# A change to a kernel

A Trainium2 kernel in Tile for eight cores. Each change is traced through the code before it is run; then its result is given, and at the end why.

## The inputs

From the reference program:

~~~python
kernel_name = 'mk_hybrid_d1_jaxref_r4_8f8ef9'
~~~

The reference program's inputs, by name, type and shape, before any split over the cores:

~~~text
L0_attn_a_x: bfloat16 [8, 1024, 256]
L0_attn_a_wq: bfloat16 [256, 256]
L0_attn_a_wk: bfloat16 [256, 256]
L0_attn_a_wv: bfloat16 [256, 256]
L0_attn_a_wo: bfloat16 [256, 256]
L0_attn_a_wg1: bfloat16 [256, 128]
L0_attn_a_wg2: bfloat16 [128, 256]
L0_attn_a_norm_w: bfloat16 [256]
L0_attn_b_Wq: bfloat16 [256, 256]
L0_attn_b_bq: bfloat16 [256]
L0_attn_b_Wk: bfloat16 [256, 256]
L0_attn_b_bk: bfloat16 [256]
L0_attn_b_Wv: bfloat16 [256, 256]
L0_attn_b_bv: bfloat16 [256]
L0_attn_b_Wo: bfloat16 [256, 256]
L0_attn_b_bo: bfloat16 [256]
L0_ffn_w_gate: bfloat16 [704, 256]
L0_ffn_w_up: bfloat16 [704, 256]
L0_ffn_w_down: bfloat16 [256, 704]
~~~

## The kernel

This version passes the check below.

~~~python
import numpy as np
import ml_dtypes
import concourse.bass as bass
import concourse.tile as tile
from concourse import mybir
from concourse.kernels.custom_comms.mesh import tile_mesh_allgather_device
F32 = mybir.dt.float32
BF = mybir.dt.bfloat16
HF = mybir.dt.float16
I32 = mybir.dt.int32
U16 = mybir.dt.uint16
U8 = mybir.dt.uint8
ALU = mybir.AluOpType
ACT = mybir.ActivationFunctionType
AX = mybir.AxisListType
ALL8 = ("core_a", "core_b", "hbm")
GROUP = [list(range(8))]
NT = 8
EPS = 1e-5
SHIFT = 160.0
PA, PF, PB, TA, TF, TB, TC = 22.0, 25.0, 26.0, 44.0, 40.0, 26.0, 12.0
def input_shard_spec():
    return {
        "L0_attn_a_x": (ALL8, None, None),
        "L0_ffn_w_down": (ALL8, None),
    }
def _tables():
    s = np.arange(128)[:, None]
    t = np.arange(128)[None, :]
    m8 = (s // 8 == t // 8) & (s <= t)
    m16 = (s // 16 == t // 16) & (s % 16 < 8) & (t % 16 >= 8)
    mA = (s // 16 < t // 16)
    masks = np.stack([m8, m16, mA], 1).astype(np.float32)
    masks = np.repeat(masks[:, :, None, :], 2, 2)
    rot = np.zeros((128, 256), np.float32)
    for h in range(8):
        for i in range(16):
            rot[h * 16 + i, h * 32 + i] = 1.0
        for i in range(8):
            rot[h * 16 + 2 * i + 1, h * 32 + 16 + 2 * i] = -1.0
            rot[h * 16 + 2 * i, h * 32 + 16 + 2 * i + 1] = 1.0
    fold = np.zeros((128, 128), np.float32)
    for h in range(4):
        for j in range(16):
            fold[h * 32 + j, h * 32 + j] = 1.0
            fold[h * 32 + 16 + j, h * 32 + j] = 1.0
    inv = (1.0 / np.float32(10000.0) ** (np.arange(0, 16, 2, dtype=np.float32) / np.float32(16))).astype(np.float32)
    ang = np.outer(np.arange(1024, dtype=np.float32), inv).astype(np.float32)
    c, sn = np.cos(ang.astype(np.float64)), np.sin(ang.astype(np.float64))
    tab = np.zeros((128, 1024), np.float32)
    for h in range(4):
        for i in range(16):
            tab[h * 32 + i] = c[:, i // 2]
            tab[h * 32 + 16 + i] = sn[:, i // 2]
    neg = np.float32(-30000.0)
    mkq = np.repeat(np.where(s > t, neg, np.float32(0)).astype(np.float32)[:, None, :], 4, 1).reshape(128, 512)
    mqk = np.repeat(np.where(t > s, neg, np.float32(0)).astype(np.float32)[:, None, :], 4, 1).reshape(128, 512)
    onr = np.zeros((1, 128), np.float32)
    onr[0, 16::32] = 1.0
    aux = (np.ascontiguousarray(mkq), np.ascontiguousarray(mqk), onr)
    return aux, masks, rot, fold, np.eye(128, dtype=np.float32), tab
def kernel(tc, ins, outs):
    nc = tc.nc
    V, S, G, T = nc.vector, nc.scalar, nc.gpsimd, nc.tensor
    out = outs[0]
    aux_np, masks_np, rot_np, fold_np, eye_np, tab_np = _tables()
    import contextlib
    st = contextlib.ExitStack()
    with st:
        cp = st.enter_context(tc.tile_pool(name="const", bufs=1))
        wk = st.enter_context(tc.tile_pool(name="work", bufs=2))
        pp = st.enter_context(tc.tile_pool(name="pp", bufs=5))
        ps = st.enter_context(tc.tile_pool(name="ps", bufs=2, space=bass.MemoryType.PSUM))
        pso = st.enter_context(tc.tile_pool(name="pso", bufs=1, space=bass.MemoryType.PSUM))
        ps3 = st.enter_context(tc.tile_pool(name="ps3", bufs=3, space=bass.MemoryType.PSUM))
        pa = st.enter_context(tc.tile_pool(name="pa", bufs=2, space=bass.MemoryType.PSUM))
        pools = {"a": ps3, "f": ps, "pob": pso}
        def c(shape, dt, name):
            return cp.tile(shape, dt, name=name)
        def mm(name="mm", tag="a"):
            return pools[tag].tile([128, 512], F32, name=name, tag=tag)
        def load(name, shape, src, dt=BF, eng=None):
            t = c(shape, dt, name)
            (eng or nc.sync).dma_start(out=t[:], in_=src)
            return t
        def cast_load(name, arr, dt):
            npdt = {BF: ml_dtypes.bfloat16, HF: np.float16, U8: np.uint8, F32: np.float32}[dt]
            d = nc.inline_tensor(np.ascontiguousarray(arr.astype(npdt)), name="tab_" + name)
            t = c(list(arr.shape), dt, name)
            S.dma_start(out=t[:], in_=d[:])
            return t
        pid_t = nc.sync.partition_id()
        eye = cast_load("eye", eye_np, BF)
        xr = ins["L0_attn_a_x"]
        xall = c([128, NT, 256], BF, "xall")
        xv = xr[0].rearrange("(n p) d -> p n d", p=128)
        nc.sync.dma_start(out=xall[:, 0], in_=xv[:, 0])
        wgu = c([88, 2, 256], BF, "wgu")
        for gi, key in enumerate(("L0_ffn_w_gate", "L0_ffn_w_up")):
            w4 = ins[key][:, :].rearrange("(b q two) k -> q two b k", b=44, two=2)
            for two in range(2):
                nc.sync.dma_start(out=wgu[two * 44:(two + 1) * 44, gi, :], in_=w4[bass.ds(pid_t, 1), two].rearrange("o b k -> (o b) k"))
        wdn = c([32, 704], BF, "wdn")
        nc.sync.dma_start(out=wdn[:], in_=ins["L0_ffn_w_down"][:, :])
        def wload(nm, key, rows):
            return load(nm, [128, rows // 128, ins[key].shape[1]], ins[key][:, :].rearrange("(c p) d -> p c d", p=128))
        wkk = wload("wk", "L0_attn_a_wk", 256)
        wq = wload("wq", "L0_attn_a_wq", 256)
        wv = wload("wv", "L0_attn_a_wv", 256)
        wg1 = wload("wg1", "L0_attn_a_wg1", 256)
        wg2 = load("wg2", [128, 256], ins["L0_attn_a_wg2"][:, :])
        masks = cast_load("masks", masks_np.reshape(128, 3 * 256), U8)
        rot = cast_load("rot", rot_np, HF)
        fold = cast_load("fold", fold_np, HF)
        eyeh = cast_load("eyeh", eye_np, HF)
        mkq = cast_load("mkq", aux_np[0], HF)
        mqk = cast_load("mqk", aux_np[1], HF)
        oncol = cast_load("oncol", np.ascontiguousarray(aux_np[2].T), F32)
        clim = c([128, 1], F32, "clim")
        V.memset(clim[:], 9.7)
        clim2 = c([128, 1], F32, "clim2")
        V.memset(clim2[:], 4.85)
        clim3 = c([128, 1], F32, "clim3")
        V.memset(clim3[:], 9.7 + float(np.log(2.0)))
        tab = cast_load("tab", tab_np, HF)
        ones = c([128, 128], BF, "ones")
        V.memset(ones[:], 1.0)
        ones256 = c([128, 128], BF, "ones256")
        V.memset(ones256[:], 1.0 / 256)
        nhalf = c([128, 1], F32, "nhalf")
        V.memset(nhalf[:], -0.5)
        ln2 = c([128, 1], F32, "ln2")
        V.memset(ln2[:], float(np.log(2.0)))
        nc.sync.dma_start(out=xall[:, 1:NT], in_=xv[:, 1:NT])
        wo = wload("wo", "L0_attn_a_wo", 256)
        nw = load("nw", [128, 2], ins["L0_attn_a_norm_w"][:].rearrange("(c p) -> p c", p=128))
        Wq = wload("Wq", "L0_attn_b_Wq", 256)
        Wk = wload("Wk", "L0_attn_b_Wk", 256)
        Wv = wload("Wv", "L0_attn_b_Wv", 256)
        Wo = wload("Wo", "L0_attn_b_Wo", 256)
        bq = load("bq", [128, 2], ins["L0_attn_b_bq"][:].rearrange("(c p) -> p c", p=128))
        bk = load("bk", [128, 2], ins["L0_attn_b_bk"][:].rearrange("(c p) -> p c", p=128))
        bv = load("bv", [128, 2], ins["L0_attn_b_bv"][:].rearrange("(c p) -> p c", p=128))
        bo = load("bo", [1, 256], ins["L0_attn_b_bo"][:].rearrange("(o d) -> o d", o=1))
        qy = c([88, 704], F32, "qy")
        qM = c([88, 704], F32, "qM")
        def quant_w(src, P, n, nm, dst_fn):
            nb = n // 16
            w3 = src.rearrange("p (b q) -> p b q", q=16)
            am = c([P, nb], F32, nm + "am")
            V.tensor_reduce(am[:], w3, AX.X, ALU.max, apply_absolute_value=True)
            sc = c([P, nb], F32, nm + "sc")
            V.tensor_scalar(sc[:], am[:], 1.0 / 6.0, 1e-12, ALU.mult, ALU.max)
            rc = c([P, nb], F32, nm + "rc")
            V.reciprocal(rc[:], sc[:])
            yield
            y = qy[0:P, 0:n]
            y3 = y.rearrange("p (b q) -> p b q", q=16)
            V.tensor_tensor(y3, w3, rc[:].unsqueeze(2).to_broadcast([P, nb, 16]), ALU.mult)
            M = qM[0:P, 0:n]
            V.tensor_scalar(M.bitcast(I32), y.bitcast(I32), 0x7F800000, None, ALU.bitwise_and)
            V.tensor_scalar(M, M, 1.0, 1.5 * 2.0 ** 22, ALU.max, ALU.mult)
            yield
            V.scalar_tensor_tensor(y, y, 1.0 - 2.0 ** -21, M, ALU.mult, ALU.add)
            V.tensor_tensor(y, y, M, ALU.subtract)
            yield
            dst_fn(y3, sc)
        shard = c([128, 544], BF, "shard")
        G.memset(shard[:, 352:544], 0.0)
        wguq = c([88, 2, 256], BF, "wguq")
        wdq = c([32, 704], BF, "wdq")
        wff = c([128, 8, 544], BF, "wff")
        woc = c([128, 2, 257], BF, "woc")
        G.memset(woc[:, :, 256:257], 1.0)
        wg = c([128, 2, 256], BF, "wg")
        WqT = c([128, 2, 512], HF, "WqT")
        WkT = c([128, 2, 512], HF, "WkT")
        WvT = c([128, 2, 256], HF, "WvT")
        WoT = c([128, 2, 256], BF, "WoT")
        bop = c([1, 256], BF, "bop")
        def put_gu(y3, sc):
            V.tensor_tensor(wguq[:].rearrange("p g (q b) -> p g b q", q=16), y3.rearrange("p (g b) q -> p g b q", g=2), sc[:].rearrange("p (g b) -> p g b", g=2).unsqueeze(3).to_broadcast([88, 2, 16, 16]), ALU.mult)
        def put_d(y3, sc):
            V.tensor_tensor(wdq[:].rearrange("p (q b) -> p b q", q=16), y3, sc[:].unsqueeze(2).to_broadcast([32, 44, 16]), ALU.mult)
        def prep_w():
            yield from quant_w(wgu[:].rearrange("p g k -> p (g k)"), 88, 512, "qg", put_gu)
            yield
            tp = ps.tile([128, 4, 88], BF, name="tpw", tag="f")
            for g in range(2):
                for kc in range(2):
                    T.transpose(tp[:, g * 2 + kc], wguq[:, g, kc * 128:(kc + 1) * 128], eye[0:88, 0:88])
            S.copy(shard[:, 0:176].rearrange("p (a b) -> p a b", b=88), tp[:, 0:2])
            S.activation(shard[:, 176:352].rearrange("p (a b) -> p a b", b=88), tp[:, 2:4], ACT.Copy, scale=0.5)
            yield
            yield from quant_w(wdn[:], 32, 704, "qd", put_d)
            yield
            tp2 = ps.tile([128, 6, 32], BF, name="tpw2", tag="f")
            for cc in range(6):
                w = min(128, 704 - cc * 128)
                T.transpose(tp2[0:w, cc], wdq[:, cc * 128:cc * 128 + w], eye[0:32, 0:32])
            S.copy(shard[:, 352:512].rearrange("p (a b) -> p a b", b=32), tp2[:, 0:5])
            S.copy(shard[0:64, 512:544], tp2[0:64, 5])
            yield
            tile_mesh_allgather_device(tc, wff[:], shard[:], "R p f -> S p R f", replica_groups=GROUP, stream="w")
        def prep_a():
            tpg = ps.tile([128, 2, 128], BF, name="tpg", tag="f")
            for kc in range(2):
                T.transpose(tpg[:, kc], wg1[:, kc], eye[:])
            wg1T = c([128, 2, 128], BF, "wg1T")
            S.copy(wg1T[:], tpg[:])
            yield
            pm = mm("pmg", "f")
            for kc in range(2):
                T.matmul(pm[:, kc * 256:(kc + 1) * 256], wg1T[:, kc], wg2[:], start=True, stop=True)
            S.copy(wg[:].rearrange("p c d -> p (c d)"), pm[:])
            yield
            nwf = c([128, 2], F32, "nwf")
            G.tensor_copy(nwf[:], nw[:])
            wos = c([128, 2, 256], BF, "wos")
            for kc in range(2):
                S.activation(wos[:, kc], wo[:, kc], ACT.Copy, scale=nwf[:, kc:kc + 1])
            yield
            pm = mm("pmo", "f")
            for kc in range(2):
                T.matmul(pm[:, 0:256], ones256[:], wos[:, kc], start=kc == 0, stop=kc == 1)
            for kc in range(2):
                V.tensor_tensor(woc[:, kc, 0:256], wos[:, kc], pm[:, 0:256], ALU.subtract)
        def prep_b():
            def permuted(w, nm, b=None):
                t = c([128, 2, 256], HF, nm)
                G.tensor_tensor(t[:].rearrange("p c (q b) -> p c q b", q=16), w[:].rearrange("p c (b q) -> p c q b", q=16),
                                w[:, :, 255:256].unsqueeze(3).to_broadcast([128, 2, 16, 16]), ALU.subtract)
                if b is not None:
                    G.tensor_copy(t[:, :, 255], b[:])
                return t
            for a in qbd:
                V.memset(a[:], 0.0)
            Wkp, Wqp, Wvp = permuted(Wk, "Wkp", bk), permuted(Wq, "Wqp", bq), permuted(Wv, "Wvp")
            yield
            for src, dst in ((Wkp, WkT), (Wqp, WqT)):
                for kc in range(2):
                    pm = mm("pmq", "f")
                    for oc in range(2):
                        T.matmul(pm[:, oc * 256:(oc + 1) * 256], src[:, oc, kc * 128:(kc + 1) * 128], rot[:], start=True, stop=True)
                    S.copy(dst[:, kc], pm[:])
                    yield
            for src, dst in ((Wvp, WvT), (Wo, WoT)):
                dt = HF if src is Wvp else BF
                tpx = ps.tile([128, 2, 256], dt, name="tpx", tag="f")
                for kc in range(2):
                    for oc in range(2):
                        T.transpose(tpx[:, kc, oc * 128:(oc + 1) * 128], src[:, oc, kc * 128:(kc + 1) * 128], (eyeh if src is Wvp else eye)[:])
                S.copy(dst[:], tpx[:])
                yield
            pm = mm("pmv", "f")
            for kc in range(2):
                T.matmul(pm[0:1, 0:256], bv[:, kc:kc + 1], WoT[:, kc], start=kc == 0, stop=kc == 1)
            V.tensor_tensor(bop[:], pm[0:1, 0:256], bo[:], ALU.add)
        Abuf = [c([128, 2, 128], BF, f"A{i}") for i in range(2)]
        for a in Abuf:
            V.memset(a[:], 0.0)
        Sf = c([128, 2, 128], F32, "Sf")
        Sb = c([128, 2, 128], BF, "Sb")
        V.memset(Sf[:], 0.0)
        V.memset(Sb[:], 0.0)
        kT = c([128, 4, 1024], HF, "kT")
        kbd = c([128, 4, 4, 128], HF, "kbd")
        V.memset(kbd[:], 0.0)
        caug = [c([128, 4, 4, 32], HF, f"caug{i}") for i in range(2)]
        for a in caug:
            V.memset(a[:], 0.0)
        rdall = c([128, NT, 16], F32, "rdall")
        qbd = [c([128, 4, 4, 128], HF, f"qbd{i}") for i in range(2)]
        vv = c([128, NT, 16, 17], BF, "vv")
        V.memset(vv[:, :, :, 16:17], 1.0)
        def layernorm(x, tag, dt=BF):
            bs = wk.tile([128, 6], F32, name="bs", tag="bs" + tag)
            V.bn_stats(bs[:], x)
            mv = wk.tile([128, 2], F32, name="mv", tag="mv" + tag)
            V.bn_aggr(mv[:], bs[:])
            ve = wk.tile([128, 1], F32, name="ve", tag="ve" + tag)
            G.tensor_scalar(ve[:], mv[:, 1:2], EPS, None, ALU.add)
            rs = wk.tile([128, 1], F32, name="rs", tag="rs" + tag)
            G.tensor_tensor(rs[:], ve[:], nhalf[:], ALU.pow)
            xn = wk.tile([128, 256], dt, name="xn", tag="xn" + tag)
            V.tensor_scalar(xn[:], x, mv[:, 0:1], rs[:], ALU.subtract, ALU.mult)
            return xn
        def transpose256(x, tag, pt, dt=BF, copy=None):
            tpz = pools[pt].tile([128, 2, 128], dt, name="tpz", tag=pt)
            for kc in range(2):
                T.transpose(tpz[:, kc], x[:, kc * 128:(kc + 1) * 128], (eye if dt == BF else eyeh)[:])
            xt = wk.tile([128, 2, 128], dt, name="xt", tag="xt" + tag)
            (copy or S.copy)(xt[:], tpz[:])
            return xt
        def round_fp4(y, n, tag):
            M = wk.tile([128, n], BF, name="M", tag="M" + tag)
            V.tensor_scalar(M[:].bitcast(U16), y[:].bitcast(U16), 0x7F80, None, ALU.bitwise_and)
            V.tensor_scalar(M[:], M[:], 1.0, 96.0, ALU.max, ALU.mult)
            V.tensor_tensor(y[:], y[:], M[:], ALU.add)
            V.tensor_tensor(y[:], y[:], M[:], ALU.subtract)
        def qb(ap):
            return ap.rearrange("p (q b) -> p q b", q=16)
        def nat(ap):
            return ap.rearrange("p (b q) -> p q b", q=16)
        def scales(v, nb, tag):
            am = wk.tile([128, nb], F32, name="am", tag="am" + tag)
            V.tensor_reduce(am[:], v, AX.X, ALU.max, apply_absolute_value=True)
            sc = wk.tile([128, nb], F32, name="sc", tag="sc" + tag)
            V.tensor_scalar(sc[:], am[:], 1.0 / 6.0, 1e-12, ALU.mult, ALU.max)
            rc = wk.tile([128, nb], BF, name="rc", tag="rc" + tag)
            with nc.allow_low_precision(reason="scales in bf16"):
                V.reciprocal(rc[:], sc[:])
            sb = wk.tile([128, nb], BF, name="sb", tag="sb" + tag)
            G.tensor_copy(sb[:], sc[:])
            return rc, sb
        x3s = {}
        x1all = c([128, NT, 256], F32, "x1all")
        x2all = c([128, NT, 256], F32, "x2all")
        def stage_a(i):
            x = xall[:, i]
            xn = layernorm(x, "a")
            yield
            xt = transpose256(xn, "a", "a")
            yield
            def projT(w):
                p = mm()
                for h in range(2):
                    for kc in range(2):
                        T.matmul(p[:, h * 128:(h + 1) * 128], w[:, kc, h * 128:(h + 1) * 128], xt[:, kc], start=kc == 0, stop=kc == 1)
                return p
            zk = projT(wkk)
            zc = wk.tile([128, 256], F32, name="zc")
            S.activation(zc[:], zk[:, 0:256], ACT.Relu, bias=clim[:], scale=-1.0)
            tk = wk.tile([128, 256], F32, name="tk")
            S.activation(tk[:], zc[:], ACT.Tanh, scale=-0.5, bias=clim2[:])
            ez = wk.tile([128, 256], F32, name="ez")
            S.activation(ez[:], zc[:], ACT.Exp, bias=clim3[:], scale=-1.0)
            yield
            zq = projT(wq)
            tq = wk.tile([128, 256], BF, name="tq")
            S.activation(tq[:], zq[:, 0:256], ACT.Tanh, scale=0.5)
            q = wk.tile([128, 256], BF, name="q")
            V.scalar_tensor_tensor(q[:], tq[:], 1.0, zq[:, 0:256], ALU.add, ALU.mult)
            yield
            pv = mm("pv")
            for kc in range(2):
                T.matmul(pv[:, 0:256], xt[:, kc], wv[:, kc], start=kc == 0, stop=kc == 1)
            v = wk.tile([128, 256], BF, name="v")
            S.activation(v[:], pv[:, 0:256], ACT.Copy, scale=1.0 / 64)
            k = wk.tile([128, 256], BF, name="k")
            G.tensor_scalar(k[:], tk[:], 0.5, 0.5, ALU.mult, ALU.add)
            f2 = wk.tile([128, 256], F32, name="f2")
            G.tensor_scalar(f2[:], tk[:], -1.0, 1.0, ALU.mult, ALU.add)
            sg = wk.tile([128, 256], F32, name="sg")
            V.tensor_scalar(sg[:], f2[:], 1.0, 0.5, ALU.is_equal, ALU.subtract)
            AR = wk.tile([128, 2, 256], F32, name="AR")
            G.tensor_tensor(AR[:, 0], f2[:], sg[:], ALU.mult)
            V.scalar_tensor_tensor(AR[:, 1], ez[:], 2.0, sg[:], ALU.add, ALU.mult)
            yield
            zg = projT(wg)
            tg = wk.tile([128, 256], BF, name="tg")
            S.activation(tg[:], zg[:, 0:256], ACT.Tanh, scale=0.5)
            yield
            a2 = AR[:].rearrange("p a (n two) -> p (a n) two", two=2)
            V.tensor_tensor(a2[:, :, 1:2], a2[:, :, 1:2], a2[:, :, 0:1], ALU.mult)
            a4 = AR[:].rearrange("p a (n q) -> p (a n) q", q=4)
            V.tensor_tensor(a4[:, :, 2:4], a4[:, :, 2:4], a4[:, :, 1:2].to_broadcast([128, 128, 2]), ALU.mult)
            a8 = AR[:].rearrange("p a (n q) -> p (a n) q", q=8)
            V.tensor_tensor(a8[:, :, 4:8], a8[:, :, 4:8], a8[:, :, 3:4].to_broadcast([128, 64, 4]), ALU.mult)
            yield
            Q = wk.tile([128, 2, 128], BF, name="Q")
            Qf = Q[:].rearrange("p h t -> p (h t)")
            V.tensor_tensor(Qf, q[:], AR[:, 0], ALU.mult)
            Kd = wk.tile([128, 2, 128], BF, name="Kd")
            Kdf = Kd[:].rearrange("p h t -> p (h t)")
            (G if i else V).tensor_tensor(Kdf, k[:], AR[:, 1], ALU.mult)
            F8 = AR[:, 0].rearrange("p (n q) -> p n q", q=8)
            K = wk.tile([128, 2, 128], BF, name="K")
            Kf = K[:].rearrange("p h t -> p (h t)")
            G.tensor_tensor(Kf.rearrange("p (n q) -> p n q", q=8), Kdf.rearrange("p (n q) -> p n q", q=8),
                            F8[:, :, 7:8].to_broadcast([128, 32, 8]), ALU.mult)
            yield
            PD = mm("PD")
            PDv = PD[:].rearrange("p (l h t) -> p l h t", l=2, h=2)
            for h in range(2):
                T.matmul(PDv[:, 0, h], Kd[:, h], Q[:, h], start=True, stop=True)
            A = Abuf[i % 2]
            for h in range(2):
                T.matmul(PDv[:, 1, h], K[:, h], Q[:, h], start=True, stop=True)
            Af = A[:].rearrange("p h t -> p (h t)")
            V.copy_predicated(Af, masks[:, 0:256], PD[:, 0:256])
            V.copy_predicated(Af, masks[:, 256:512], PD[:, 256:512])
            yield
            tot = wk.tile([128, 32], F32, name="t8", tag="t8")
            G.tensor_copy(tot[:], F8[:, :, 7])
            def up(L, tot):
                n = 256 // (2 * L)
                t2 = tot[:].rearrange("p (n two) -> p n two", two=2)
                q2 = Qf.rearrange("p (n two q) -> p n two q", two=2, q=L)
                k2 = Kf.rearrange("p (n two q) -> p n two q", two=2, q=L)
                V.tensor_tensor(q2[:, :, 1], q2[:, :, 1], t2[:, :, 0:1].to_broadcast([128, n, L]), ALU.mult)
                G.tensor_tensor(k2[:, :, 0], k2[:, :, 0], t2[:, :, 1:2].to_broadcast([128, n, L]), ALU.mult)
                nt = wk.tile([128, n], F32, name=f"t{2*L}", tag=f"t{2*L}")
                G.tensor_tensor(nt[:], t2[:, :, 0], t2[:, :, 1], ALU.mult)
                return nt
            tot = up(8, tot)
            PA = mm("PA")
            PAv = PA[:, 0:256].rearrange("p (h t) -> p h t", h=2)
            for h in range(2):
                T.matmul(PAv[:, h], K[:, h], Q[:, h], start=True, stop=True)
            yield
            tot = up(16, tot)
            for h in range(2):
                for b in range(2):
                    o = b * 64
                    T.matmul(PAv[o:o + 32, h, o + 32:o + 64], K[:, h, o:o + 32], Q[:, h, o + 32:o + 64], start=True, stop=True)
            yield
            tot = up(32, tot)
            for h in range(2):
                T.matmul(PAv[0:64, h, 64:128], K[:, h, 0:64], Q[:, h, 64:128], start=True, stop=True)
            V.copy_predicated(Af, masks[:, 512:768], PA[:, 0:256])
            yield
            tot = up(64, tot)
            po = mm("po")
            for h in range(2):
                T.matmul(po[:, h * 128:(h + 1) * 128], v[:, h * 128:(h + 1) * 128], A[:, h], start=True, stop=False)
                T.matmul(po[:, h * 128:(h + 1) * 128], Sb[:, h], Q[:, h], start=False, stop=True)
            og = wk.tile([128, 2, 128], BF, name="og")
            V.scalar_tensor_tensor(og[:].rearrange("p h t -> p (h t)"), tg[:], 1.0, po[:, 0:256], ALU.add, ALU.mult)
            og2 = wk.tile([128, 2, 128], BF, name="og2")
            G.tensor_tensor(og2[:], og[:], og[:], ALU.mult)
            yield
            if i + 1 < NT:
                ktp = ps3.tile([128, 2, 128], BF, name="ktp", tag="a")
                for h in range(2):
                    T.transpose(ktp[:, h], K[:, h], eye[:])
                kt = wk.tile([128, 2, 128], BF, name="kt")
                S.copy(kt[:], ktp[:])
                pkv = mm("pkv")
                for h in range(2):
                    T.matmul(pkv[:, h * 128:(h + 1) * 128], kt[:, h], v[:, h * 128:(h + 1) * 128], start=True, stop=True)
                for h in range(2):
                    V.scalar_tensor_tensor(Sf[:, h], Sf[:, h], tot[:, h:h + 1], pkv[:, h * 128:(h + 1) * 128], ALU.mult, ALU.add)
                G.tensor_copy(Sb[:], Sf[:])
            yield
            py = mm("py")
            for h in range(2):
                T.matmul(py[:, 0:257], og[:, h], woc[:, h], start=h == 0, stop=h == 1)
            for h in range(2):
                T.matmul(py[:, 260:261], og2[:, h], ones[:, 0:1], start=h == 0, stop=h == 1)
            stt = wk.tile([128, 4], F32, name="stt")
            V.tensor_scalar(stt[:, 0:1], py[:, 256:257], 1.0 / 256, None, ALU.mult)
            V.tensor_scalar(stt[:, 1:2], py[:, 260:261], 1.0 / 256, EPS, ALU.mult, ALU.add)
            G.tensor_tensor(stt[:, 2:3], stt[:, 0:1], stt[:, 0:1], ALU.mult)
            G.tensor_tensor(stt[:, 1:2], stt[:, 1:2], stt[:, 2:3], ALU.subtract)
            G.tensor_tensor(stt[:, 3:4], stt[:, 1:2], nhalf[:], ALU.pow)
            yield
            x1 = x1all[:, i]
            V.scalar_tensor_tensor(qb(x1), nat(py[:, 0:256]), stt[:, 3:4], nat(x), ALU.mult, ALU.add)
        def ffn(x, tag, fin, late):
            xn = layernorm(x, "f" + tag)
            yield
            x3 = qb(xn[:])
            rc, sb = scales(xn[:].rearrange("p (q b) -> p b q", q=16), 16, "x" + tag)
            y = wk.tile([128, 256], BF, name="y", tag="y" + tag)
            V.tensor_tensor(qb(y[:]), x3, rc[:].unsqueeze(1).to_broadcast([128, 16, 16]), ALU.mult)
            yield
            round_fp4(y, 256, "x" + tag)
            xq = wk.tile([128, 256], BF, name="xq", tag="xq" + tag)
            (V if late else G).tensor_tensor(qb(xq[:]), qb(y[:]), sb[:].unsqueeze(1).to_broadcast([128, 16, 16]), ALU.mult)
            yield
            xt = transpose256(xq, "f" + tag, "f", copy=V.tensor_copy if late else None)
            yield
            h = wk.tile([128, 704], BF, name="h", tag="h" + tag)
            for half in range(2):
                pg = mm("pg", "f")
                pu = mm("pu", "f")
                for gi, p in ((0, pg), (1, pu)):
                    for kc in range(2):
                        o = (gi * 2 + kc) * 88
                        T.matmul(p[:, 0:352].rearrange("p (r n) -> p r n", r=4), xt[:, kc], wff[:, half * 4:half * 4 + 4, o:o + 88], start=kc == 0, stop=kc == 1)
                tg = wk.tile([128, 352], BF, name="tgf", tag="tgf" + tag)
                S.activation(tg[:], pg[:, 0:352], ACT.Tanh, scale=0.5)
                sl = wk.tile([128, 352], BF, name="sl", tag="sl" + tag)
                V.scalar_tensor_tensor(sl[:], tg[:], 1.0, pg[:, 0:352], ALU.add, ALU.mult)
                if late:
                    V.tensor_tensor(h[:, half * 352:(half + 1) * 352], sl[:], pu[:, 0:352], ALU.mult)
                else:
                    us = wk.tile([128, 352], BF, name="us", tag="us" + tag)
                    S.copy(us[:], pu[:, 0:352])
                    V.tensor_tensor(h[:, half * 352:(half + 1) * 352], sl[:], us[:], ALU.mult)
                yield
            rc, sb = scales(h[:].rearrange("p (q b) -> p b q", q=16), 44, "h" + tag)
            yield
            y = wk.tile([128, 704], BF, name="yh", tag="yh" + tag)
            V.tensor_tensor(qb(y[:]), qb(h[:]), rc[:].unsqueeze(1).to_broadcast([128, 16, 44]), ALU.mult)
            yield
            round_fp4(y, 704, "h" + tag)
            yield
            hq = y
            (V if late else G).tensor_tensor(qb(hq[:]), qb(y[:]), sb[:].unsqueeze(1).to_broadcast([128, 16, 44]), ALU.mult)
            yield
            tph = ps.tile([128, 6, 128], BF, name="tph", tag="f")
            for cc in range(6):
                w = min(128, 704 - cc * 128)
                T.transpose(tph[0:w, cc], hq[:, cc * 128:cc * 128 + w], eye[:])
            ht = wk.tile([128, 6, 128], BF, name="ht", tag="ht" + tag)
            cpy = V.tensor_copy if late else S.copy
            cpy(ht[:, 0:5], tph[:, 0:5])
            cpy(ht[0:64, 5], tph[0:64, 5])
            yield
            pf = mm("pf", "f")
            for cc in range(6):
                w = min(128, 704 - cc * 128)
                T.matmul(pf[:, 0:256].rearrange("p (r n) -> p r n", r=8), ht[0:w, cc], wff[0:w, :, 352 + cc * 32:384 + cc * 32], start=cc == 0, stop=cc == 5)
            yield
            fin(pf)
        def stage_f1(i):
            x1 = x1all[:, i]
            def fin(pf):
                x2 = x2all[:, i]
                V.tensor_tensor(qb(x2), nat(pf[:, 0:256]), qb(x1), ALU.add)
            yield from ffn(x1, "1", fin, i >= NT - 2)
        def stage_f2(i):
            x3 = x3s[i]
            def fin(pf):
                xo = wk.tile([128, 256], BF, name="xo")
                V.tensor_tensor(nat(xo[:]), nat(pf[:, 0:256]), qb(x3[:]), ALU.add)
                ga = wk.tile([128, 8, 256], BF, name="ga")
                tile_mesh_allgather_device(tc, ga[:], xo[:], "R p f -> S p R f", replica_groups=GROUP, stream="o")
                nc.sync.dma_start(out=out[:, i * 128:(i + 1) * 128, :].rearrange("r p d -> p r d"), in_=ga[:])
            yield from ffn(x3[:], "2", fin, i >= 5)
        def stage_b(i, exact=False):
            x = x2all[:, i]
            xn = layernorm(x, "b", HF)
            G.memset(xn[:, 255:256], 1.0)
            yield
            xt = transpose256(xn, "b", "a", HF)
            sl = slice(i * 128, (i + 1) * 128)
            yield
            q0 = wk.tile([128, 4, 128], HF, name="q0")
            for a, w in ((1, WkT), (0, WqT))[exact:]:
                p = mm("mmb", "a")
                for g in range(4):
                    o = p[:, g * 128:(g + 1) * 128]
                    for kc in range(2):
                        T.matmul(o, w[:, kc, g * 128:(g + 1) * 128], xt[:, kc], start=kc == 0, stop=kc == 1)
                cs = wk.tile([128, 4, 128], HF, name="cs", tag=f"cs{a}")
                src = p[:]
                if i < 5 and not exact:
                    pc = wk.tile([128, 512], HF, name="pc")
                    S.copy(pc[:], p[:])
                    src = pc[:]
                V.tensor_tensor(cs[:], src.rearrange("p (g t) -> p g t", g=4), tab[:, sl].unsqueeze(1).to_broadcast([128, 4, 128]), ALU.mult)
                csf = cs[:].rearrange("p g t -> p (g t)")
                yield
                pf = mm("pfold", "a")
                T.matmul(pf[:], fold[:], csf, start=True, stop=True)
                if a == 1:
                    S.activation(kT[:, :, sl], pf[:].rearrange("p (g t) -> p g t", g=4), ACT.Identity, bias=oncol[:])
                else:
                    S.copy(q0[:].rearrange("p g t -> p (g t)"), pf[:])
                yield
            mx = wk.tile([128, 16], F32, name="mx")
            if i == 0 or exact:
                for j in range(i + 1):
                    for h in range(4):
                        V.tensor_copy(kbd[h * 32:(h + 1) * 32, :, h, :], kT[h * 32:(h + 1) * 32, :, j * 128:(j + 1) * 128])
                    mj = wk.tile([128, 16], F32, name="mj") if j else mx
                    for g in range(4):
                        p = mm("psub", "a")
                        T.matmul(p[:], q0[:, g], kbd[:, g].rearrange("p h t -> p (h t)"), start=True, stop=j != i)
                        if j == i:
                            T.matmul(p[:], eyeh[:], mqk[:], start=False, stop=True)
                        V.tensor_reduce(mj[:, g * 4:(g + 1) * 4], p[:].rearrange("p (h t) -> p h t", h=4), AX.X, ALU.max)
                    if j:
                        V.tensor_tensor(mx[:], mx[:], mj[:], ALU.max)
            else:
                p = mm("psub", "a")
                for g in range(4):
                    T.matmul(p[:, g * 64:(g + 1) * 64].rearrange("p (h t) -> p h t", h=4), q0[:, g], kbd[:, g, :, 0:128:8], start=True, stop=True)
                V.tensor_reduce(mx[:], p[:, 0:256].rearrange("p (h t) -> p h t", h=16), AX.X, ALU.max)
            ca = caug[i % 2]
            V.tensor_scalar(ca[:].rearrange("p g h t -> p (g h) t")[:, :, 16], mx[:], -1.0, -SHIFT, ALU.mult, ALU.add)
            yield
            pf = mm("pfold2", "a")
            T.matmul(pf[:], fold[:], csf, start=True, stop=False)
            for g in range(4):
                T.matmul(pf[:, g * 128:(g + 1) * 128], ca[:, g].rearrange("p h t -> p (h t)"), eyeh[:], start=False, stop=g == 3)
            qd = qbd[i % 2]
            pf3 = pf[:].rearrange("p (g t) -> p g t", g=4)
            for h in range(4):
                S.copy(qd[h * 32:(h + 1) * 32, :, h, :], pf3[h * 32:(h + 1) * 32])
            yield
            if not exact:
                pv = mm("pvb", "a")
                for kc in range(2):
                    T.matmul(pv[:, 0:256], xt[:, kc], WvT[:, kc], start=kc == 0, stop=kc == 1)
                S.copy(vv[:, i, :, 0:16], pv[:, 0:256].rearrange("p (h d) -> p h d", d=16))
            yield
            yield "b2"
            po = mm("pob", "pob")
            for g in range(4):
                for j in range(i + 1):
                    sp = mm("sp", "a") if i >= 6 and not exact and (g * (i + 1) + j) % 3 == 2 else pa.tile([128, 512], F32, name="sp")
                    T.matmul(sp[:], kT[:, g, j * 128:(j + 1) * 128], qd[:, g].rearrange("p h t -> p (h t)"), start=True, stop=j != i)
                    if j == i:
                        T.matmul(sp[:], eyeh[:], mkq[:], start=False, stop=True)
                    P = pp.tile([128, 4, 128], BF, name="P")
                    S.activation(P[:].rearrange("p h t -> p (h t)"), sp[:], ACT.Exp, scale=0.25)
                    for hh in range(4):
                        h = g * 4 + hh
                        T.matmul(po[:, h * 17:(h + 1) * 17], P[:, hh], vv[:, j, h], start=h == 0 and j == 0, stop=h == 15 and j == i)
                    yield
            p3 = po[:, 0:272].rearrange("p (h d) -> p h d", d=17)
            rd = rdall[:, i]
            V.reciprocal(rd, p3[:, :, 16])
            ao = wk.tile([128, 256], BF, name="ao")
            V.tensor_tensor(ao[:].rearrange("p (h d) -> p h d", d=16), p3[:, :, 0:16], rd.unsqueeze(2).to_broadcast([128, 16, 16]), ALU.mult)
            yield
            at = transpose256(ao, "o", "pob")
            yield
            pw = mm("pw", "pob")
            for kc in range(2):
                T.matmul(pw[:, 0:256], at[:, kc], WoT[:, kc], start=kc == 0, stop=False)
            T.matmul(pw[:, 0:256], ones[0:1, :], bop[:], start=False, stop=True)
            x3 = wk.tile([128, 256], F32, name="x3")
            V.tensor_tensor(qb(x3[:]), nat(pw[:, 0:256]), qb(x), ALU.add)
            x3s[i] = x3
        safe = []
        def check_safe():
            ok = c([128, NT * 16], F32, "ok")
            V.tensor_scalar(ok[:], rdall[:].rearrange("p n h -> p (n h)"), 1e-30, None, ALU.is_ge)
            okm = c([128, 2], BF, "okm")
            V.memset(okm[:], 1.0)
            with nc.allow_low_precision(reason="flags are 0 or 1"):
                V.tensor_reduce(okm[:, 0:1], ok[:], AX.X, ALU.min)
            oka = c([128, 8, 2], BF, "oka")
            tile_mesh_allgather_device(tc, oka[:], okm[:], "R p f -> S p R f", replica_groups=GROUP, stream="o")
            okr = c([128, 1], BF, "okr")
            with nc.allow_low_precision(reason="flags are 0 or 1"):
                V.tensor_reduce(okr[:], oka[:].rearrange("p r f -> p (r f)"), AX.X, ALU.min)
            po = mm("pok", "pob")
            T.matmul(po[0:1, 0:1], okr[:], ones[:, 0:1], start=True, stop=True)
            oki = c([1, 1], I32, "oki")
            V.tensor_copy(oki[:], po[0:1, 0:1])
            return oki
        def chain(i):
            t = PA * i
            for _ in stage_a(i):
                t += TA / 17
                yield t
            t = max(t, TA + PF * i)
            for _ in stage_f1(i):
                t += TF / 14
                yield t
            t = max(t, TA + TF + PB * i)
            d = TB / 9
            for r in stage_b(i):
                if r == "b2":
                    d = (TC + 2.0 * i) / (4 + 4 * (i + 1))
                t += d
                yield t
            if i == NT - 1:
                safe.append(check_safe())
            for _ in stage_f2(i):
                t += TF / 14
                yield t
        def flat(g, t, d, n):
            for _ in g:
                t += d / n
                yield t
        live = [[1.0, 0, flat(prep_w(), 1.0, 14.0, 12)], [0.0, 1, flat(prep_a(), 0.0, 8.0, 5)], [9.0, 2, flat(prep_b(), 9.0, 14.0, 9)]]
        live += [[PA * i, 3 + i, chain(i)] for i in range(NT)]
        while live:
            e = min(live)
            try:
                e[0] = next(e[2])
            except StopIteration:
                live.remove(e)
        nsafe = nc.values_load(safe[0][0:1, 0:1], min_val=0, max_val=128)
        with tc.If(nsafe < 128):
            for i in range(NT):
                for _ in stage_b(i, True):
                    pass
                for _ in stage_f2(i):
                    pass
~~~

## The check

Each version is built for the chip and then run in the instruction-level simulator with its race detector on. The run must end, and the outputs must be finite and agree with the reference within bounds. A version can fail by a data race, a semaphore race, a deadlock, NaN or inf, wrong values, a read of memory that it has not written, or a refusal by the build. The simulator fills memory that was never written with NaN and refuses most reads of bytes that still belong to an earlier tile. Tile gives a tile its slot at its first write; tiles of one tag take their slots in the order in which the code first writes them, while other ready work may be reordered; a deadlock over slots is found when the kernel is built.

## Change 1, to the kernel above

~~~diff
--- before.py
+++ after.py
@@ -278,10 +278,8 @@
             V.bn_stats(bs[:], x)
             mv = wk.tile([128, 2], F32, name="mv", tag="mv" + tag)
             V.bn_aggr(mv[:], bs[:])
-            ve = wk.tile([128, 1], F32, name="ve", tag="ve" + tag)
-            G.tensor_scalar(ve[:], mv[:, 1:2], EPS, None, ALU.add)
             rs = wk.tile([128, 1], F32, name="rs", tag="rs" + tag)
-            G.tensor_tensor(rs[:], ve[:], nhalf[:], ALU.pow)
+            G.tensor_scalar(rs[:], mv[:, 1:2], EPS, -0.5, ALU.add, ALU.pow)
             xn = wk.tile([128, 256], dt, name="xn", tag="xn" + tag)
             V.tensor_scalar(xn[:], x, mv[:, 0:1], rs[:], ALU.subtract, ALU.mult)
             return xn
~~~

### Trace

1. The diff has one hunk, in `layernorm`. It removes the tile `ve` (tags `vea`, `vef1`, `vef2`, `veb`; [128, 1] F32, two slots each in `wk`) and its `G.tensor_scalar(ve[:], mv[:, 1:2], EPS, None, ALU.add)`. It replaces `G.tensor_tensor(rs[:], ve[:], nhalf[:], ALU.pow)` with `G.tensor_scalar(rs[:], mv[:, 1:2], EPS, -0.5, ALU.add, ALU.pow)`. No PSUM bank, explicit semaphore or loop bound is touched.

2. Argument order. Elsewhere the code writes `V.tensor_scalar(sc[:], am[:], 1.0 / 6.0, 1e-12, ALU.mult, ALU.max)`, that is out, in, scalar1, scalar2, op0, op1. On GpSimd the two-op form also stands: `G.tensor_scalar(k[:], tk[:], 0.5, 0.5, ALU.mult, ALU.add)`. The new call therefore reads (var + EPS) then pow(-0.5). The operand order of the second op is result op scalar2, as in `V.tensor_scalar(sg[:], f2[:], 1.0, 0.5, ALU.is_equal, ALU.subtract)`, which needs (is_equal) - 0.5. So the result is (var + EPS)^(-0.5), the same mathematics as the old pair.

3. Is `pow` legal on GpSimd in the tensor_scalar form? The old line used `ALU.pow` on G in tensor_tensor, and the kernel still has `G.tensor_tensor(stt[:, 3:4], stt[:, 1:2], nhalf[:], ALU.pow)`. The opcode is thus known on that engine with a tensor exponent. With an immediate exponent as op1, the Trainium skill does not say that any restriction holds; both ops are arithmetic, so there is no mixing of bitwise and arithmetic classes. Nothing printed names a refusal.

4. Memory and dtype. `mv` is [128, 2] F32 in SBUF, `mv[:, 1:2]` is 4-byte aligned at byte 4, and `rs` is F32 in SBUF. GpSimd may not touch PSUM, as the Trainium skill's PSUM page states; neither operand is there. Immediates are fp32, so EPS 1e-5 and -0.5 are carried as such. -0.5 is exact.

5. Reads before writes. `V.bn_aggr(mv[:], bs[:])` writes both columns of `mv`, mean and variance. The new G op reads column 1 and `V.tensor_scalar(xn[:], x, mv[:, 0:1], rs[:], ALU.subtract, ALU.mult)` reads column 0 and `rs`. All of `rs` [128, 1] is written. No name `ve` remains in `layernorm`.

6. Ordering. Formerly the chain was V (bn_aggr), G (add), G (pow), V (xn). The `ve` dependency between the two G instructions goes with the tile. Now it is V, G, V with the RAW edge on `mv` and the RAW edge on `rs`, both across engines, drawn by Tile from the access history. There is no explicit wait in this function to lose. Does a GpSimd core read another core's partitions? The operation is elementwise per partition, so no.

7. Slots. For tag `rsa` with two slots, the third first write waits for release of the first `rs`, whose last reader is the first `xn` op on V. That V op depends on `mv`, `rs` and a slot in `xna`, freed by the transposes of trip 0. For i = 0, 1, 2 the rotation is slot 0, 1, 0; the last trip, i = 7, uses slot 1. The writer of `rs` formerly was the same engine in the same place, and `ve` added one more rotation. Removing a tile removes waits without adding one. The fallback loop calls `layernorm` with tags `b` and `f2` in the same order, where the same holds. Space: four tags times two slots shrink, so SBUF use falls.

8. Values. Could the variance be negative or zero, giving NaN? `bn_aggr` yields a non-negative variance; EPS is added first, so the base is at least about 1e-5 and pow gives at most about 316. Could the result differ from the old? The intermediate sum was rounded to F32 in `ve`, and now stays in the engine's fp32 arithmetic, so any difference is at the last bit of fp32. Afterwards `xn` is rounded to BF or HF, and FP4 rounding could flip only at ties moved by that bit.

9. `nhalf` is still written by `V.memset(nhalf[:], -0.5)` and still read in `stage_a` for `stt`, so no dangling tile and no missing reader.

10. Weighing: no order is lost, no slot is added, and the value is the same. The riskiest new access is the immediate `pow` as op1 on GpSimd; the two-op form on G in `k` and the tensor `pow` on G in `stt` support it, though neither shows the exact pairing. The forecast is a pass, with a refusal by the build as the remaining risk.

Verdict before the run: it passes the check (chance of passing: 88 in 100).

### Result

The version was refused by the build.

~~~text
AssertionError: tensor_scalar on nc.gpsimd: op0=add and op1=pow must each be one of bypass, add, subtract, mult, max, min, is_equal, is_gt, is_ge, is_le, is_lt, the Pool engine's TENSOR_SCALAR op set (neuron-cc: NCC_IXCG966 "Instruction engine check failed (Pool)"; a bit-vector op pair is a Vector-engine-only form there, NCC_IBIR766). not_equal and the bit-vector ops run on nc.vector.tensor_scalar; divide, pow, mod and abs_max on neither engine's tensor_scalar
~~~

## Why change 1 failed

Another version passed the same check. Against the failing version:

~~~diff
--- before.py
+++ after.py
@@ -278,8 +278,10 @@
             V.bn_stats(bs[:], x)
             mv = wk.tile([128, 2], F32, name="mv", tag="mv" + tag)
             V.bn_aggr(mv[:], bs[:])
+            ve = wk.tile([128, 1], F32, name="ve", tag="ve" + tag)
+            G.tensor_scalar(ve[:], mv[:, 1:2], EPS, None, ALU.add)
             rs = wk.tile([128, 1], F32, name="rs", tag="rs" + tag)
-            G.tensor_scalar(rs[:], mv[:, 1:2], EPS, -0.5, ALU.add, ALU.pow)
+            G.tensor_tensor(rs[:], ve[:], nhalf[:], ALU.pow)
             xn = wk.tile([128, 256], dt, name="xn", tag="xn" + tag)
             V.tensor_scalar(xn[:], x, mv[:, 0:1], rs[:], ALU.subtract, ALU.mult)
             return xn
@@ -661,6 +663,7 @@
                 yield t
             if i == NT - 1:
                 safe.append(check_safe())
+            t += {5: 8.0, 6: 16.0}.get(i, 0.0)
             for _ in stage_f2(i):
                 t += TF / 14
                 yield t
~~~

The build stops at the one line the change adds: `G.tensor_scalar(rs[:], mv[:, 1:2], EPS, -0.5, ALU.add, ALU.pow)`. The message states the deciding rule: on `nc.gpsimd`, each op of a `tensor_scalar` must be one of bypass, add, subtract, mult, max, min, is_equal, is_gt, is_ge, is_le, is_lt. Here op0 `add` is in the set and op1 `pow` is not, so the assertion fires on the pair. The message adds that `pow` runs on neither engine's `tensor_scalar`, so no such line on V would be accepted either.

The kernel before the change took the same power through another instruction, `G.tensor_tensor(rs[:], ve[:], nhalf[:], ALU.pow)`, whose exponent is a [128, 1] tensor of -0.5. That form passes the check; the rule quoted is about TENSOR_SCALAR only.

The first hunk of the repair brings back the tile `ve`, the single-op `G.tensor_scalar(ve[:], mv[:, 1:2], EPS, None, ALU.add)`, and the tensor `pow`. That removes the illegal op pair, so it cures the fault and does not just hide it. The second hunk only adds to `t` for i = 5 and 6, which shifts the order in which the chains are advanced. It touches no `tensor_scalar`, and the kernel before the change passes without it.

On a chip. The build refuses this version, so no program exists and nothing reaches a chip.

The trace in hindsight. Step 3 went wrong. It took `G.tensor_tensor(stt[:, 3:4], stt[:, 1:2], nhalf[:], ALU.pow)` as evidence that `pow` is known "on that engine" and carried this to `tensor_scalar`, a different instruction with its own op set. It then closed on "Nothing printed names a refusal", which is the absence of a rule.

The printed code gave a hint, though not the set itself: a [128, 1] tile `nhalf` is filled with -0.5 only so that both powers can be tensor by tensor, and `layernorm` spent a second instruction and a tile `ve` on it. In the lines printed, two-op `G.tensor_scalar` calls use only `mult` and `add`, and no `tensor_scalar` on V or G uses `pow`. The exact set comes from the message alone.

Step 10 did name this pair as the riskiest access and a build refusal as the remaining risk, yet weighed it too lightly. Step 7 has a slip: the first `xn` op takes a free slot of `xna`, and it is the `xn` op of trip 2 that waits for the transposes of trip 0. Its conclusion, that removing `ve` adds no wait, still stands. Otherwise steps 2 and 4 to 9, on argument order, bytes, ordering, slots and values, hold against the printed code but did not decide the case.

To carry over. When a change moves an ALU op from `tensor_tensor` into the scalar form of `tensor_scalar` on GpSimd, check that op against the Pool TENSOR_SCALAR set named in the message; `pow` accepted in the tensor form does not show it is accepted there.
